# Transformer layer: causal grouped-query attention, quantized matmul, and routed LoRA feed-forward

A Trainium2 kernel in Tile, and a series of changes to it. Each change is traced through the code, then its result is given.

The kernel keeps the eight row blocks `xt` of both batches in SBUF as the residual and adds each stage's result to them. Layer-normed tokens are transposed on TensorE through the four `ps_mm` banks, then projected into rotary `qT` and `kT` and into `v`. For each chunk `c` and token block `t`, `softmax` produces four `p` tiles, and the probabilities held from the step before are transposed by `attend`, evacuated into `pt` and multiplied with `v` into one bank `pv`, with 32 partitions for each `s`. The output projection, a quantized product with the context and a feed-forward with routed low-rank experts follow, most of their weights streaming through the 16 slots of pool `w`. Tile generates the semaphores from tile accesses, and a slot passes on when every access of its old tile is done.

## The inputs

The reference program's inputs, by name, type and shape:

~~~text
x: float32 [2, 512, 1024]
ctx_4096: float32 [2, 1024, 1024]
L0_attn_w_qkv: float32 [1536, 1024]
L0_attn_b_qkv: float32 [1536]
L0_attn_w_o: float32 [1024, 1024]
L0_attn_b_o: float32 [1024]
L0_xattn_x1_scale: float32 [1]
L0_xattn_x1_zp: float32 [1]
L0_xattn_x2_scale: float32 [1]
L0_xattn_x2_zp: float32 [1]
L0_ffn_W_org: float32 [1024, 1024]
L0_ffn_lora_down: float32 [8, 1024, 64]
L0_ffn_lora_up: float32 [8, 64, 1024]
L0_ffn_lora_keys: float32 [8, 128]
L0_ffn_Wq: float32 [128, 1024]
~~~

## The kernel

This version passes the check below.

~~~python
import math
from contextlib import ExitStack
import concourse.bass as bass
import concourse.tile as tile
from concourse import mybir
from concourse.masks import make_identity
from concourse._compat import with_exitstack
F32 = mybir.dt.float32
AF = mybir.ActivationFunctionType
ALU = mybir.AluOpType
AX = mybir.AxisListType
P = 128
B, S, D = 2, 512, 1024
NH, NKV, HD = 32, 8, 32
CTX = 1024
E, R = 8, 64
KD = 128
NT = S // P
NK = D // P
NC = NH * HD // P
KV = NKV * HD
EPS = 1e-5
QMIN, QMAX = 0.0, 255.0
ROUND = 1.5 * 2.0**23
MASKED = -1e20
BIG = 3.0e38
@with_exitstack
def kernel_body(
    ctx: ExitStack,
    tc: tile.TileContext,
    x: bass.AP,
    cx: bass.AP,
    wqT: bass.AP,
    wkvT: bass.AP,
    bqk: bass.AP,
    bv: bass.AP,
    woT: bass.AP,
    bo: bass.AP,
    qp: bass.AP,
    worgT: bass.AP,
    down: bass.AP,
    up: bass.AP,
    keysT: bass.AP,
    wqfT: bass.AP,
    cos: bass.AP,
    sin: bass.AP,
    out: bass.AP,
):
    nc = tc.nc
    const = ctx.enter_context(tc.tile_pool(name="const", bufs=1))
    xres = ctx.enter_context(tc.tile_pool(name="xres", bufs=1))
    act = ctx.enter_context(tc.tile_pool(name="act", bufs=3))
    wpool = ctx.enter_context(tc.tile_pool(name="w", bufs=16))
    s4 = ctx.enter_context(tc.tile_pool(name="s4", bufs=2))
    kvp = ctx.enter_context(tc.tile_pool(name="kv", bufs=1))
    rope = ctx.enter_context(tc.tile_pool(name="rope", bufs=2))
    pp = ctx.enter_context(tc.tile_pool(name="p", bufs=8))
    ptp = ctx.enter_context(tc.tile_pool(name="pt", bufs=4))
    small = ctx.enter_context(tc.tile_pool(name="small", bufs=2))
    stat = ctx.enter_context(tc.tile_pool(name="stat", bufs=8))
    ps_mm = ctx.enter_context(tc.tile_pool(name="ps_mm", bufs=4, space=bass.MemoryType.PSUM))
    ps_sc = ctx.enter_context(tc.tile_pool(name="ps_sc", bufs=3, space=bass.MemoryType.PSUM))
    ps_pv = ctx.enter_context(tc.tile_pool(name="ps_pv", bufs=1, space=bass.MemoryType.PSUM))
    xt = [xres.tile([P, D], F32, tag=f"x{i}", name=f"x{i}") for i in range(B * NT)]
    def load_x(b):
        for t in range(NT):
            i = b * NT + t
            nc.sync.dma_start(xt[i], x[i * P : (i + 1) * P, :])
    def load_w(src, name):
        rows, n = src.shape
        per = min(1024 // n, rows // P)
        tiles = []
        for j in range(rows // P // per):
            t = wpool.tile([P, per, n], F32, tag="w", name=f"{name}{j}")
            nc.sync.dma_start(
                t, src[j * per * P : (j + 1) * per * P, :].rearrange("(c p) n -> p c n", p=P)
            )
            tiles.append(t)
        return lambda k: tiles[k // per][:, k % per, :]
    load_x(0)
    bqk_sb = const.tile([P, NC + 2], F32, tag="bqk", name="bqk_sb")
    nc.scalar.dma_start(bqk_sb, bqk)
    bo_sb = s4.tile([P, D], F32, tag="once", name="bo_sb", bufs=1)
    nc.scalar.dma_start(bo_sb, bo.broadcast_to([P, D]))
    bv_sb = const.tile([P, KV], F32, tag="bv", name="bv_sb")
    nc.scalar.dma_start(bv_sb, bv.broadcast_to([P, KV]))
    cos_sb = const.tile([P, S], F32, tag="cos", name="cos_sb")
    nc.scalar.dma_start(cos_sb, cos)
    sin_sb = const.tile([P, S], F32, tag="sin", name="sin_sb")
    nc.scalar.dma_start(sin_sb, sin)
    qp_sb = const.tile([P, 4], F32, tag="qp", name="qp_sb")
    nc.scalar.dma_start(qp_sb, qp.broadcast_to([P, 4]))
    keys_sb = const.tile([P, E], F32, tag="keys", name="keys_sb")
    nc.scalar.dma_start(keys_sb, keysT)
    wkv = load_w(wkvT, "wkv")
    wq = load_w(wqT, "wq")
    load_x(1)
    ident = const.tile([P, P], F32, tag="ident", name="ident")
    make_identity(nc, ident)
    ones = const.tile([P, P], F32, tag="ones", name="ones")
    nc.gpsimd.memset(ones, 1.0)
    eps = const.tile([P, 1], F32, tag="eps", name="eps")
    nc.gpsimd.memset(eps, EPS)
    mask = const.tile([P, S], F32, tag="mask", name="mask")
    nc.gpsimd.memset(mask, 0.0)
    nc.gpsimd.affine_select(
        out=mask[:, S - P :],
        in_=mask[:, S - P :],
        compare_op=ALU.is_ge,
        fill=MASKED,
        base=0,
        pattern=[[-1, P]],
        channel_multiplier=1,
    )
    inv_s = const.tile([P, 2], F32, tag="invs", name="inv_s")
    nc.vector.reciprocal(inv_s[:, 0:1], qp_sb[:, 0:1])
    nc.vector.reciprocal(inv_s[:, 1:2], qp_sb[:, 2:3])
    turn = [0]
    def evacuate(dst, src):
        turn[0] ^= 1
        if turn[0]:
            nc.scalar.copy(dst, src)
        else:
            nc.vector.tensor_copy(dst, src)
    def layernorm(src, name):
        st = small.tile([P, 2, 6], F32, tag="bnst", name=f"st_{name}")
        for h in range(2):
            nc.vector.bn_stats(st[:, h, :], src[:, h * 512 : (h + 1) * 512])
        mv = small.tile([P, 2], F32, tag="mv", name=f"mv_{name}")
        nc.vector.bn_aggr(mv, st.rearrange("p a b -> p (a b)"))
        rstd = small.tile([P, 1], F32, tag="rstd", name=f"rstd_{name}")
        nc.scalar.activation(rstd, mv[:, 1:2], AF.Sqrt, bias=eps)
        nc.vector.reciprocal(rstd, rstd)
        xn = s4.tile([P, D], F32, tag="xn", name=f"xn_{name}")
        nc.vector.tensor_scalar(xn, src, mv[:, 0:1], rstd, ALU.subtract, ALU.mult)
        return xn
    def quantize(t, which):
        z = qp_sb[:, 2 * which + 1 : 2 * which + 2]
        nc.vector.tensor_scalar(t, t, inv_s[:, which : which + 1], z, ALU.mult, ALU.add)
        nc.vector.tensor_scalar(t, t, QMIN, QMAX, ALU.max, ALU.min)
        nc.vector.tensor_scalar(t, t, ROUND, ROUND, ALU.add, ALU.subtract)
    def dequantize(dst, src, which):
        s = qp_sb[:, 2 * which : 2 * which + 1]
        z = qp_sb[:, 2 * which + 1 : 2 * which + 2]
        nc.vector.tensor_scalar(dst, src, z, s, ALU.subtract, ALU.mult)
    def transpose_into(dst, t, src, name, evac):
        for g in range(NK // 4):
            ps = ps_mm.tile([P, 4, P], F32, tag="mm", name=f"tr_{name}_{g}")
            for j in range(4):
                k = 4 * g + j
                nc.tensor.transpose(ps[:, j, :], src[:, k * P : (k + 1) * P], ident)
            evac(dst[:, 4 * g : 4 * g + 4, t * P : (t + 1) * P], ps)
    def token_matmul(b, t, lhs, rhs, n, extra=()):
        i = b * NT + t
        terms = [(lhs(k), rhs(k)) for k in range(n)] + list(extra)
        for h in range(2):
            cols = slice(h * 512, (h + 1) * 512)
            ps = ps_mm.tile([P, 512], F32, tag="mm", name=f"o_{b}_{t}_{h}")
            for k, (l, r) in enumerate(terms):
                nc.tensor.matmul(
                    ps, l[:, t * P : (t + 1) * P], r[:, cols], start=(k == 0), stop=(k == len(terms) - 1)
                )
            nc.vector.tensor_tensor(xt[i][:, cols], xt[i][:, cols], ps, ALU.add)
    xT = []
    for b in range(B):
        dst = act.tile([P, NK, S], F32, tag="act", name=f"xT{b}")
        for t in range(NT):
            i = b * NT + t
            xn = layernorm(xt[i], f"a{i}")
            transpose_into(dst, t, xn, f"a{i}", evacuate)
            nc.gpsimd.tensor_tensor(xt[i], xt[i], bo_sb, ALU.add)
        xT.append(dst)
    swap = [i ^ 1 for i in range(32)]
    def project_rope(dst, b, w, col, bias_col, name):
        ps = ps_mm.tile([P, S], F32, tag="mm", name=f"pj_{name}")
        for k in range(NK):
            nc.tensor.matmul(
                ps, w(k)[:, col : col + P], xT[b][:, k, :], start=(k == 0), stop=(k == NK - 1)
            )
        raw = rope.tile([P, S], F32, tag="raw", name=f"raw_{name}")
        nc.scalar.activation(raw, ps, AF.Identity, bias=bqk_sb[:, bias_col : bias_col + 1])
        sh = rope.tile([P, S], F32, tag="sh", name=f"sh_{name}", bufs=1)
        nc.vector.stream_shuffle(sh, raw, swap)
        nc.gpsimd.tensor_tensor(raw, raw, cos_sb, ALU.mult)
        nc.vector.tensor_tensor(sh, sh, sin_sb, ALU.mult)
        nc.vector.tensor_tensor(dst, raw, sh, ALU.add)
    def project_kv(b):
        kT = kvp.tile([P, 2, S], F32, tag="kT", name=f"kT{b}")
        for c in range(2):
            project_rope(kT[:, c, :], b, wkv, c * P, NC + c, f"k{b}_{c}")
        v = kvp.tile([P, NT, KV], F32, tag="v", name=f"v{b}")
        for t in range(NT):
            ps = ps_mm.tile([P, KV], F32, tag="mm", name=f"v_{b}_{t}")
            for k in range(NK):
                nc.tensor.matmul(
                    ps,
                    xT[b][:, k, t * P : (t + 1) * P],
                    wkv(k)[:, KV : 2 * KV],
                    start=(k == 0),
                    stop=(k == NK - 1),
                )
            nc.vector.tensor_tensor(v[:, t, :], ps, bv_sb, ALU.add)
        return kT, v
    def project_q(b, c):
        qT = rope.tile([P, S], F32, tag="qT", name=f"qT{b}_{c}")
        project_rope(qT, b, wq, c * P, c, f"q{b}_{c}")
        return qT
    scale = 1.0 / math.sqrt(HD)
    def softmax(b, c, t, qT, kT):
        klen = (t + 1) * P
        got = []
        for s in range(4):
            rows = slice(32 * s, 32 * s + 32)
            n = f"{b}_{c}_{t}_{s}"
            sc = ps_sc.tile([P, S], F32, tag="sc", name=f"sc_{n}")
            nc.tensor.matmul(
                sc[:, :klen],
                qT[rows, t * P : (t + 1) * P],
                kT[rows, c // 4, :klen],
                start=True,
                stop=True,
            )
            p = pp.tile([P, S], F32, tag="p", name=f"p_{n}")
            nmax = stat.tile([P, 1], F32, tag="nmax", name=f"nmax_{n}")
            nc.vector.tensor_tensor_reduce(
                out=p[:, :klen],
                in0=sc[:, :klen],
                in1=mask[:, S - klen :],
                scale=-scale,
                scalar=BIG,
                op0=ALU.add,
                op1=ALU.min,
                accum_out=nmax,
            )
            den = stat.tile([P, 1], F32, tag="den", name=f"den_{n}")
            nc.scalar.activation(
                p[:, :klen], p[:, :klen], AF.Exp, bias=nmax, scale=-1.0, accum_out=den
            )
            nc.vector.reciprocal(den, den)
            nc.gpsimd.tensor_scalar(p[:, :klen], p[:, :klen], den, 1.0, ALU.mult, ALU.mult)
            got.append(p)
        return got
    def attend(b, c, t, probs, v, pv):
        for s in range(4):
            n = f"{b}_{c}_{t}_{s}"
            klen = (t + 1) * P
            h = 4 * (c // 4) + s
            ps = ps_mm.tile([P, S], F32, tag="mm", name=f"pt_{n}")
            for kb in range(t + 1):
                blk = slice(kb * P, (kb + 1) * P)
                nc.tensor.transpose(ps[:, blk], probs[s][:, blk], ident)
            pt = ptp.tile([P, S], F32, tag="pt", name=f"ptsb_{n}")
            evacuate(pt[:, :klen], ps[:, :klen])
            for kb in range(t + 1):
                nc.tensor.matmul(
                    pv[32 * s : 32 * s + 32, t * P : (t + 1) * P],
                    v[:, kb, h * HD : (h + 1) * HD],
                    pt[:, kb * P : (kb + 1) * P],
                    start=(kb == 0),
                    stop=(kb == t),
                )
    oT = []
    for b in range(B):
        kT, v = project_kv(b)
        o = act.tile([P, NC, S], F32, tag="act", name=f"oT{b}")
        qT = project_q(b, 0)
        held = None
        pv = None
        for c in range(NC):
            nxt = None
            for t in range(NT):
                probs = softmax(b, c, t, qT, kT)
                if t == 1 and c + 1 < NC:
                    nxt = project_q(b, c + 1)
                if held is not None:
                    hc, ht, hp = held
                    if ht == 0:
                        pv = ps_pv.tile([P, S], F32, tag="pv", name=f"pv_{b}_{hc}")
                    attend(b, hc, ht, hp, v, pv)
                    if ht == NT - 1:
                        nc.scalar.copy(o[:, hc, :], pv)
                held = (c, t, probs)
            qT = nxt
        hc, ht, hp = held
        attend(b, hc, ht, hp, v, pv)
        nc.scalar.copy(o[:, hc, :], pv)
        oT.append(o)
    wo = load_w(woT, "wo")
    for b in range(B):
        for t in range(NT):
            token_matmul(b, t, lambda k: oT[b][:, k, :], wo, NC)
    def load_ctx(b):
        src = cx[b]
        tiles = []
        for k in range(CTX // P):
            t = wpool.tile([P, D], F32, tag="w", name=f"ctx{b}_{k}")
            nc.sync.dma_start(t, src[k * P : (k + 1) * P, :])
            quantize(t, 1)
            dequantize(t, t, 1)
            tiles.append(t)
        return tiles
    q1T = []
    q2 = []
    for b in range(B):
        q2.append(load_ctx(b))
        dst = act.tile([P, NK, S], F32, tag="act", name=f"q1T{b}")
        for t in range(NT):
            i = b * NT + t
            xn = layernorm(xt[i], f"b{i}")
            quantize(xn, 0)
            transpose_into(dst, t, xn, f"b{i}", lambda d, s: dequantize(d, s, 0))
        q1T.append(dst)
        for t in range(NT):
            token_matmul(b, t, lambda k: q1T[b][:, k, :], lambda k: q2[b][k], CTX // P)
    wqf_sb = s4.tile([P, NK, KD], F32, tag="once", name="wqf_sb", bufs=1)
    nc.sync.dma_start(wqf_sb, wqfT.rearrange("(c p) n -> p c n", p=P))
    wdown = load_w(down, "down")
    worg = load_w(worgT, "worg")
    wup = load_w(up, "up")
    NE = E * R // P
    kscale = 1.0 / (S * math.sqrt(KD))
    for b in range(B):
        dst = act.tile([P, NK, S], F32, tag="act", name=f"x3T{b}")
        for t in range(NT):
            i = b * NT + t
            xn = layernorm(xt[i], f"c{i}")
            transpose_into(dst, t, xn, f"c{i}", evacuate)
        xsum = small.tile([P, NK], F32, tag="xsum", name=f"xsum{b}")
        nc.vector.tensor_reduce(xsum, dst, AX.X, ALU.add)
        psq = ps_sc.tile([P, 1], F32, tag="sc", name=f"psq{b}")
        for k in range(NK):
            nc.tensor.matmul(
                psq, wqf_sb[:, k, :], xsum[:, k : k + 1], start=(k == 0), stop=(k == NK - 1)
            )
        qcol = small.tile([P, 1], F32, tag="qcol", name=f"qcol{b}")
        nc.vector.tensor_copy(qcol, psq)
        qrep = small.tile([P, P], F32, tag="qrep", name=f"qrep{b}", bufs=1)
        nc.vector.tensor_scalar(qrep, ones, qcol, None, ALU.mult)
        pss = ps_sc.tile([P, E], F32, tag="sc", name=f"pss{b}")
        nc.tensor.matmul(pss, qrep, keys_sb, start=True, stop=True)
        rmax = small.tile([P, 1], F32, tag="rmax", name=f"rmax{b}")
        nc.vector.tensor_reduce(rmax, pss, AX.X, ALU.max)
        nc.vector.tensor_scalar(rmax, rmax, -kscale, None, ALU.mult)
        ex = small.tile([P, E], F32, tag="ex", name=f"ex{b}")
        rden = small.tile([P, 1], F32, tag="rden", name=f"rden{b}")
        nc.scalar.activation(ex, pss, AF.Exp, bias=rmax, scale=kscale, accum_out=rden)
        nc.vector.reciprocal(rden, rden)
        coef = small.tile([P, NE], F32, tag="coef", name=f"coef{b}")
        pairs = ex.rearrange("p (j e) -> p j e", e=2)
        for e in range(2):
            half = slice(e * R, (e + 1) * R)
            nc.vector.tensor_scalar(
                coef[half, :], pairs[half, :, e], rden[half, :], None, ALU.mult
            )
        hs = []
        for j in range(NE):
            ps = ps_mm.tile([P, S], F32, tag="mm", name=f"h_{b}_{j}")
            for k in range(NK):
                nc.tensor.matmul(
                    ps,
                    wdown(k)[:, j * P : (j + 1) * P],
                    dst[:, k, :],
                    start=(k == 0),
                    stop=(k == NK - 1),
                )
            h = ptp.tile([P, S], F32, tag="pt", name=f"hsb_{b}_{j}")
            nc.scalar.activation(h, ps, AF.Copy, scale=coef[:, j : j + 1])
            hs.append(h)
        for t in range(NT):
            i = b * NT + t
            token_matmul(
                b, t, lambda k: dst[:, k, :], worg, NK, [(hs[j], wup(j)) for j in range(NE)]
            )
            nc.sync.dma_start(out[i * P : (i + 1) * P, :], xt[i])
_OUTS = [((B * S, D), "float32")]
def _layout(i):
    import numpy as np
    f32 = np.float32
    w, bias = np.asarray(i["L0_attn_w_qkv"]), np.asarray(i["L0_attn_b_qkv"])
    heads = [4 * (4 * (c // 4) + s) + c % 4 for c in range(NC) for s in range(4)]
    perm = np.concatenate([np.arange(h * HD, (h + 1) * HD) for h in heads])
    qd = NH * HD
    inv_freq = 1.0 / np.power(f32(10000.0), np.arange(0, HD, 2, dtype=f32) / f32(HD))
    ang = np.arange(S, dtype=f32)[None, :] * inv_freq.astype(f32)[:, None]
    cos = np.tile(np.repeat(np.cos(ang), 2, axis=0), (P // HD, 1))
    sign = np.tile(np.array([-1.0, 1.0], f32), P // 2)[:, None]
    sin = np.tile(np.repeat(np.sin(ang), 2, axis=0), (P // HD, 1)) * sign
    qk_bias = np.concatenate([bias[:qd][perm], bias[qd : qd + KV]])
    given = {
        "x": np.asarray(i["x"]).reshape(B * S, D),
        "ctx": np.asarray(i["ctx_4096"]),
        "wqT": w[:qd][perm].T,
        "wkvT": w[qd:].T,
        "bqk": qk_bias.reshape(NC + 2, P).T,
        "bv": bias[qd + KV :].reshape(1, KV),
        "woT": np.asarray(i["L0_attn_w_o"]).T[perm],
        "bo": np.asarray(i["L0_attn_b_o"]).reshape(1, D),
        "qp": np.concatenate(
            [np.asarray(i[f"L0_xattn_{n}"]).reshape(1) for n in ("x1_scale", "x1_zp", "x2_scale", "x2_zp")]
        ).reshape(1, 4),
        "worgT": np.asarray(i["L0_ffn_W_org"]).T,
        "down": np.asarray(i["L0_ffn_lora_down"]).transpose(1, 0, 2).reshape(D, E * R),
        "up": np.asarray(i["L0_ffn_lora_up"]).reshape(E * R, D),
        "keysT": np.asarray(i["L0_ffn_lora_keys"]).T,
        "wqfT": np.asarray(i["L0_ffn_Wq"]).T,
        "cos": cos.astype(f32),
        "sin": sin.astype(f32),
    }
    return {f"in_{n}_dram": np.ascontiguousarray(a) for n, a in given.items()}
def kernel(**inputs):
    import numpy as _np
    import concourse.bacc as _bacc
    import concourse.tile as _tile
    from concourse import mybir as _mybir
    from concourse.bass_utils import run_bass_kernel_spmd as _run
    nc = _bacc.Bacc("TRN2", target_bir_lowering=False, num_devices=1)
    arrays = _layout(inputs)
    args = []
    for name, a in arrays.items():
        args.append(nc.dram_tensor(name, a.shape, _mybir.dt.from_np(a.dtype), kind="ExternalInput").ap())
    for i, (shape, dtype) in enumerate(_OUTS):
        dt = _mybir.dt.from_np(_np.dtype(dtype))
        args.append(nc.dram_tensor(f"out_{i}_dram", shape, dt, kind="ExternalOutput").ap())
    with _tile.TileContext(nc) as tc:
        kernel_body(tc, *args)
    r = _run(nc, [arrays], core_ids=[0])
    return r.results[0]["out_0_dram"].reshape(B, S, D)
~~~

## The check

Each version is built for the chip and then run in the instruction-level simulator with its race detector on. The run must end, and the outputs must be finite and agree with the reference within bounds. A version can fail by a data race (a PSUM bank conflict among them), a semaphore race, a deadlock, NaN or inf, wrong values, a read of memory that it has not written, or a refusal by the build. The simulator fills memory that was never written with NaN and refuses most reads of bytes that still belong to an earlier tile. Tile gives a tile its slot at its first write; tiles of one tag take their slots in the order in which the code first writes them, while other ready work may be reordered; a deadlock over slots is found when the kernel is built.

## Change 1, to the kernel above

~~~diff
--- before.py
+++ after.py
@@ -241,17 +241,20 @@
             got.append(p)
         return got
     def attend(b, c, t, probs, v, pv):
+        klen = (t + 1) * P
+        pts = []
         for s in range(4):
             n = f"{b}_{c}_{t}_{s}"
-            klen = (t + 1) * P
-            h = 4 * (c // 4) + s
             ps = ps_mm.tile([P, S], F32, tag="mm", name=f"pt_{n}")
             for kb in range(t + 1):
                 blk = slice(kb * P, (kb + 1) * P)
                 nc.tensor.transpose(ps[:, blk], probs[s][:, blk], ident)
             pt = ptp.tile([P, S], F32, tag="pt", name=f"ptsb_{n}")
             evacuate(pt[:, :klen], ps[:, :klen])
-            for kb in range(t + 1):
+            pts.append(pt)
+        for kb in range(t + 1):
+            for s in range(4):
+                h = 4 * (c // 4) + s
                 nc.tensor.matmul(
                     pv[32 * s : 32 * s + 32, t * P : (t + 1) * P],
                     v[:, kb, h * HD : (h + 1) * HD],
~~~

In `attend`, the transposes and evacuations of all four `s` now come first, and the matmuls into `pv` follow in a second nest with `kb` outside `s`. Two things are to be checked: whether the `pt` each matmul reads holds the transposed probabilities of that matmul's own `s`, and whether the four accumulation groups, now interleaved in one bank of `pv`, leave each other's written-bits intact.

The first loop executes `pt = ptp.tile([P, S], F32, tag="pt", name=f"ptsb_{n}")` four times, for `s` from 0 to 3, and each time binds the same Python name. `pts.append(pt)` stores all four, but no line reads `pts`. The second nest rebinds `s` and `h`, while its moving operand is still `pt[:, kb * P : (kb + 1) * P]`. After the first loop that name means the tile of `s` = 3. The matmul into `pv[32 * s : 32 * s + 32, ...]` therefore multiplies the values of head `h` by the probabilities of `s` = 3. Only one row group in four is right.

The tile `pv` is 512 fp32 wide, one 2 KiB bank. `start=(kb == 0)` clears written-bits in that bank on the 32-partition quadrant written, and the four `s` occupy four quadrants. The interleaved groups leave each other alone.

Every byte read has been written, so the run ends with finite numbers. The heads of `s` = 0, 1 and 2, 24 of 32, enter `o` with wrong weights.

Verdict: it gives wrong values.

Result: the version gave wrong values.

~~~text
output 0 (2, 512, 1024): relative error 2.045e-01 (under 2e-2 is asked for); farthest at (1, 10, 970): -27.881938934326172 for 24.205482482910156
~~~

## Change 2, to the kernel above

~~~diff
--- before.py
+++ after.py
@@ -56,7 +56,7 @@
     rope = ctx.enter_context(tc.tile_pool(name="rope", bufs=2))
     pp = ctx.enter_context(tc.tile_pool(name="p", bufs=8))
     ptp = ctx.enter_context(tc.tile_pool(name="pt", bufs=4))
-    small = ctx.enter_context(tc.tile_pool(name="small", bufs=2))
+    small = ctx.enter_context(tc.tile_pool(name="small", bufs=4))
     stat = ctx.enter_context(tc.tile_pool(name="stat", bufs=8))
     ps_mm = ctx.enter_context(tc.tile_pool(name="ps_mm", bufs=4, space=bass.MemoryType.PSUM))
     ps_sc = ctx.enter_context(tc.tile_pool(name="ps_sc", bufs=3, space=bass.MemoryType.PSUM))
@@ -241,17 +241,20 @@
             got.append(p)
         return got
     def attend(b, c, t, probs, v, pv):
+        klen = (t + 1) * P
+        pts = []
         for s in range(4):
             n = f"{b}_{c}_{t}_{s}"
-            klen = (t + 1) * P
-            h = 4 * (c // 4) + s
             ps = ps_mm.tile([P, S], F32, tag="mm", name=f"pt_{n}")
             for kb in range(t + 1):
                 blk = slice(kb * P, (kb + 1) * P)
                 nc.tensor.transpose(ps[:, blk], probs[s][:, blk], ident)
             pt = ptp.tile([P, S], F32, tag="pt", name=f"ptsb_{n}")
             evacuate(pt[:, :klen], ps[:, :klen])
-            for kb in range(t + 1):
+            pts.append(pt)
+        for kb in range(t + 1):
+            for s in range(4):
+                h = 4 * (c // 4) + s
                 nc.tensor.matmul(
                     pv[32 * s : 32 * s + 32, t * P : (t + 1) * P],
                     v[:, kb, h * HD : (h + 1) * HD],
~~~

The pool `small` goes from two buffers to four, and `attend` finishes all four transposes and evacuations before a `kb`-outer, `s`-inner nest of matmuls into `pv`. Two things are to be checked: whether all SBUF pools together, with the larger `small`, stay within the usable bytes of a partition, and whether the `pt` each matmul reads belongs to that matmul's `s`.

A tile occupies a multiple of 32 bytes per partition. In KiB the pools ahead of `small` take: `const` 8.1875, `xres` 32, `act` 48, `w` 64, `s4` 12, `kv` 8, `rope` 10, `p` 16, `pt` 8. That is 206.1875. In `small`, `bnst` takes 64 bytes, eight other tags 32 each, and `qrep` 512 once. Two buffers make 1.125 KiB and four make 1.75. `stat` adds 0.5.

The Trainium skill's page "SBUF — State Buffer" gives about 208 KiB usable of a partition's 224. With two buffers the sum is 207.8125, which leaves less than 0.2 KiB. The growth of `small` is 0.625, and the new sum is 208.4375. About 1.8 KiB is left for `small` and `stat`, which together now ask for 2.25, so the build cannot place both.

There is a second fault. The second nest of `attend` reads `pt`, which after the first loop names the tile of `s` = 3, so three of four row groups of `pv` would be wrong. Pools are placed at build, before any matmul runs, so the lack of space is met first.

Verdict: the build refuses it.

Result: the version was refused by the build.

~~~text
ValueError: Not enough space for pool "small" with 1.75 kb per partition, max_allocated=0 in MemoryType.SB. There was 1.65625 kb per partition left
  Pool allocated at kernel.py:59
  line 428, in kernel: kernel_body(tc, *args)
~~~

## Change 3, to the kernel above

~~~diff
--- before.py
+++ after.py
@@ -54,9 +54,9 @@
     s4 = ctx.enter_context(tc.tile_pool(name="s4", bufs=2))
     kvp = ctx.enter_context(tc.tile_pool(name="kv", bufs=1))
     rope = ctx.enter_context(tc.tile_pool(name="rope", bufs=2))
-    pp = ctx.enter_context(tc.tile_pool(name="p", bufs=8))
+    pp = ctx.enter_context(tc.tile_pool(name="p", bufs=7))
     ptp = ctx.enter_context(tc.tile_pool(name="pt", bufs=4))
-    small = ctx.enter_context(tc.tile_pool(name="small", bufs=2))
+    small = ctx.enter_context(tc.tile_pool(name="small", bufs=4))
     stat = ctx.enter_context(tc.tile_pool(name="stat", bufs=8))
     ps_mm = ctx.enter_context(tc.tile_pool(name="ps_mm", bufs=4, space=bass.MemoryType.PSUM))
     ps_sc = ctx.enter_context(tc.tile_pool(name="ps_sc", bufs=3, space=bass.MemoryType.PSUM))
~~~

The pool `p` goes from eight buffers to seven, and the pool `small` from two to four. Two things are to be checked: whether the fourth `p` tile of a `softmax` call can get its slot from the held `probs` through transposes in `attend` that do not themselves wait on that tile, and whether the SBUF pools together fit the usable bytes of a partition.

Each `softmax` call writes four `p` tiles while `held` keeps four from the step before. With seven slots, three new tiles fit at once, and the fourth takes the slot of the held `probs[0]`. The last readers of that tile are the `nc.tensor.transpose(ps[:, blk], probs[s][:, blk], ident)` calls of the following `attend` at `s` = 0. They need `ident`, finished probabilities and an `mm` slot. Earlier `mm` tiles belong to the previous `attend`, to `project_q` or, at the start of a batch, to `project_kv`. They are emptied by `evacuate`, by the `AF.Identity` activation into `raw` and by the add into `v`, and none of these reads or waits for a new `p` tile. The writer that waits is a VectorE reduction, while the transposes are TensorE work that is ready, so they run and free the slot.

In KiB, `const` 8.1875, `xres` 32, `act` 48, `w` 64, `s4` 12, `kv` 8, `rope` 10, `p` 14 and `pt` 8 make 204.1875. `small` at four buffers is 1280 bytes plus 512 for `qrep`, 1.75, and `stat` is 0.5. The total of 206.4375 lies below the usable 208 or so.

Verdict: it passes the check.

Result: the version passed the check.

## Change 4, on top of change 3

~~~diff
--- before.py
+++ after.py
@@ -80,7 +80,7 @@
     load_x(0)
     bqk_sb = const.tile([P, NC + 2], F32, tag="bqk", name="bqk_sb")
     nc.scalar.dma_start(bqk_sb, bqk)
-    bo_sb = s4.tile([P, D], F32, tag="once", name="bo_sb", bufs=1)
+    bo_sb = s4.tile([P, D], F32, tag="bo", name="bo_sb", bufs=1)
     nc.scalar.dma_start(bo_sb, bo.broadcast_to([P, D]))
     bv_sb = const.tile([P, KV], F32, tag="bv", name="bv_sb")
     nc.scalar.dma_start(bv_sb, bv.broadcast_to([P, KV]))
@@ -312,8 +312,7 @@
         q1T.append(dst)
         for t in range(NT):
             token_matmul(b, t, lambda k: q1T[b][:, k, :], lambda k: q2[b][k], CTX // P)
-    wqf_sb = s4.tile([P, NK, KD], F32, tag="once", name="wqf_sb", bufs=1)
-    nc.sync.dma_start(wqf_sb, wqfT.rearrange("(c p) n -> p c n", p=P))
+    wqf = load_w(wqfT, "wqf")
     wdown = load_w(down, "down")
     worg = load_w(worgT, "worg")
     wup = load_w(up, "up")
@@ -330,7 +329,7 @@
         psq = ps_sc.tile([P, 1], F32, tag="sc", name=f"psq{b}")
         for k in range(NK):
             nc.tensor.matmul(
-                psq, wqf_sb[:, k, :], xsum[:, k : k + 1], start=(k == 0), stop=(k == NK - 1)
+                psq, wqf(k), xsum[:, k : k + 1], start=(k == 0), stop=(k == NK - 1)
             )
         qcol = small.tile([P, 1], F32, tag="qcol", name=f"qcol{b}")
         nc.vector.tensor_copy(qcol, psq)
~~~

`bo_sb` gets its own tag `bo`, and `wqfT` is loaded by `load_w` into the pool `w` instead of into `wqf_sb`. Two things are to be checked: whether the `w` tiles from `wqf` to `wup` can all get slots among 16 without waiting on a release that itself waits on them, and whether `wqf(k)` is the block that `wqf_sb[:, k, :]` was.

In `load_w`, `per` is `min(1024 // n, rows // P)`. `wqf` gives one tile, `down` four, `worg` eight and `up` four: 17 tiles of tag `w` for 16 slots. All are read in both trips of `for b in range(B)`, so none is released before trip `b` = 1. The last tile of `up` waits, and the first release it can hope for is that of `wqf`, after the `psq` matmuls of `b` = 1.

Those matmuls read `xsum`, reduced from the second `x3T`, which transposes fill through tag `mm`. In code order the eight `token_matmul` tiles of `b` = 0 precede them. Each sums twelve terms, and the twelfth reads `wup(3)`. Four such tiles hold all four `mm` slots unfinished, the fifth waits, and the transposes stand behind it. So `psq` never runs, `wqf` keeps its slot, and `wup(3)` is never loaded. The circle is closed.

For `wqf`, `per` is 8, so `wqf(k)` is `tiles[0][:, k, :]` under the same `"(c p) n -> p c n"` layout. The block is the right one, but the build cannot order the work.

Verdict: it deadlocks.

Result: the version deadlocked.

~~~text
DeadlockException: Deadlock detected!
Tile up3_5826 (needed by I-5827, InstDMACopy from kernel.py::75) is waiting for a slot of tag 'w' of pool 'w' (bufs=16); all of that tag's slots are held by down0_5796, down1_5798, down2_5800, down3_5802, up0_5820, up1_5822, up2_5824, worg0_5804, worg1_5806, worg2_5808, worg3_5810, worg4_5812, worg5_5814, worg6_5816, worg7_5818, wqf0_5794.
Tile xn_c6_6157 (needed by I-6158, InstTensorScalarPtr from kernel.py::135) is waiting for a slot of tag 'xn' of pool 's4' (bufs=2); all of that tag's slots are held by xn_c4_6113, xn_c5_6135.
Tile o_0_2_0_6046 (needed by I-6047, InstMatmult from kernel.py::160) is waiting for a slot of tag 'mm' of pool 'ps_mm' (bufs=4); all of that tag's slots are held by o_0_0_0_5988, o_0_0_1_6002, o_0_1_0_6017, o_0_1_1_6031.
[cut]
~~~

## Change 5, to the kernel above

~~~diff
--- before.py
+++ after.py
@@ -241,21 +241,24 @@
             got.append(p)
         return got
     def attend(b, c, t, probs, v, pv):
+        klen = (t + 1) * P
+        pts = []
         for s in range(4):
             n = f"{b}_{c}_{t}_{s}"
-            klen = (t + 1) * P
-            h = 4 * (c // 4) + s
             ps = ps_mm.tile([P, S], F32, tag="mm", name=f"pt_{n}")
             for kb in range(t + 1):
                 blk = slice(kb * P, (kb + 1) * P)
                 nc.tensor.transpose(ps[:, blk], probs[s][:, blk], ident)
             pt = ptp.tile([P, S], F32, tag="pt", name=f"ptsb_{n}")
             evacuate(pt[:, :klen], ps[:, :klen])
-            for kb in range(t + 1):
+            pts.append(pt)
+        for kb in range(t + 1):
+            for s in range(4):
+                h = 4 * (c // 4) + s
                 nc.tensor.matmul(
                     pv[32 * s : 32 * s + 32, t * P : (t + 1) * P],
                     v[:, kb, h * HD : (h + 1) * HD],
-                    pt[:, kb * P : (kb + 1) * P],
+                    pts[s][:, kb * P : (kb + 1) * P],
                     start=(kb == 0),
                     stop=(kb == t),
                 )
~~~

In `attend`, the four evacuated tiles are collected in `pts`, and the matmuls into `pv` run afterwards with `kb` outside `s`, reading `pts[s]`. Two things are to be checked: whether the four `pt` tiles now live together fit the slots of `ptp` without a circular wait, and whether the four interleaved accumulation groups in one bank of `pv` leave each other's written-bits intact.

Pool `ptp` has four slots of 2 KiB, and one `attend` call writes four `pt` tiles, all kept until the second nest. A new tile for some `s` needs the slot of the preceding call's tile, whose last reader is that call's matmul at `kb == t`. That matmul needs only its own four finished tiles, `v` and `pv`. A new `pv` needs the `nc.scalar.copy(o[:, hc, :], pv)` of the chunk before, which follows earlier calls only. Each `mm` tile is released by its `evacuate`. Every wait points backwards, so there is no circle, and `pts[s]` is the tile of the current `s`.

`pv` is one 2 KiB bank. By the Trainium skill's page "PSUM — Partial Sum Buffer", the first matmul of a group clears the bits of that bank only on the 32-partition quadrants it writes. Each group writes rows `32 * s` to `32 * s + 31`, one whole quadrant, so its `start=(kb == 0)` cannot touch the other three. Within a quadrant the matmuls still run from `kb` = 0 to `t`, since TensorE completes them in program order, and each adds to its own partial sum.

Verdict: it passes the check.

Result: the version passed the check.

## Change 6, on top of change 5

~~~diff
--- before.py
+++ after.py
@@ -54,9 +54,9 @@
     s4 = ctx.enter_context(tc.tile_pool(name="s4", bufs=2))
     kvp = ctx.enter_context(tc.tile_pool(name="kv", bufs=1))
     rope = ctx.enter_context(tc.tile_pool(name="rope", bufs=2))
-    pp = ctx.enter_context(tc.tile_pool(name="p", bufs=8))
+    pp = ctx.enter_context(tc.tile_pool(name="p", bufs=7))
     ptp = ctx.enter_context(tc.tile_pool(name="pt", bufs=4))
-    small = ctx.enter_context(tc.tile_pool(name="small", bufs=2))
+    small = ctx.enter_context(tc.tile_pool(name="small", bufs=4))
     stat = ctx.enter_context(tc.tile_pool(name="stat", bufs=8))
     ps_mm = ctx.enter_context(tc.tile_pool(name="ps_mm", bufs=4, space=bass.MemoryType.PSUM))
     ps_sc = ctx.enter_context(tc.tile_pool(name="ps_sc", bufs=3, space=bass.MemoryType.PSUM))
~~~

The pool `p` goes from eight buffers to seven and `small` from two to four, with `attend` still collecting its tiles in `pts`. Two things are to be checked: whether the SBUF pools together fit the usable bytes of a partition, and whether the last `p` tile of a `softmax` call gets its slot from transposes of the held `probs` that can run while that tile waits.

The pools ahead of `small` take, in KiB, `const` 8.1875, `xres` 32, `act` 48, `w` 64, `s4` 12, `kv` 8, `rope` 10, `p` 14 and `pt` 8, together 204.1875. `small` with four buffers holds four sets of 320 bytes plus one `qrep` of 512, 1.75. `stat` holds sixteen 32-byte tiles, 0.5. The sum of 206.4375 fits in the usable 208 or so: `p` gives up 2 KiB and `small` takes 0.625.

With `held` keeping four `p` tiles, three of seven slots are free, and the fourth tile of a `softmax` call waits for the held `probs[0]`. Its last readers are the transposes at `s` = 0 in the first loop of `attend`. They write an `mm` tile and need neither a `pt` slot nor the new probabilities. Older `mm` tiles of `project_q` and `project_kv` drain into `raw` and `v`, and those of `attend` drain through `evacuate`, whose `pt` slots come back after the preceding call's matmuls on `pts[s]`. Those need only older tiles, `v` and `pv`. So the transposes run while the VectorE reduction waits, and `probs[0]` hands over its slot.

Verdict: it passes the check.

Result: the version passed the check.
